# Second half of the FFN-input FP4 quantisation for the last batch moved from VectorE to GpSimd, helpers made local to the GpSimd program, schedule constants moved to the top of the file

A Trainium2 kernel in raw Bass, reviewed for correctness before it was run.

## The reference

~~~python
import numpy as np
import jax
import jax.numpy as jnp
def _softmax(x, axis=-1):
    return jax.nn.softmax(x, axis=axis)
def _gelu(x):
    return jax.nn.gelu(x, approximate=True)
def _silu(x):
    return jax.nn.silu(x)
def _sigmoid(x):
    return jax.nn.sigmoid(x)
def _layernorm(x, axis=-1, eps=1e-05):
    m = jnp.mean(x, axis=axis, keepdims=True)
    v = jnp.var(x, axis=axis, keepdims=True)
    return (x - m) / jnp.sqrt(v + eps)
def _scatter_add(tgt, idx, src, axis=0):
    return tgt.at[idx].add(src)
def _segment_sum(src, seg, n):
    return jax.ops.segment_sum(src, seg, n)
kernel_name = 'mk_decoder_preln_d1_seqx_r8_9c7a1d'
def setup_inputs(seed: int=0):
    np.random.seed(seed)
    _w = jnp.asarray
    def _rec_inputs():
        import jax
        import jax.numpy as jnp
        _rk = jax.random.key(seed)
        x = -0.0002928 + 1 * jax.random.normal(jax.random.fold_in(_rk, 1), (4, 512, 128), jnp.float32)
        _lenS = 512 - jax.random.randint(jax.random.fold_in(_rk, 7), (4,), 0, max(1, 512 // 4) + 1, jnp.int32)
        _lenS2 = 32 - jax.random.randint(jax.random.fold_in(_rk, 8), (4,), 0, max(1, 32 // 4) + 1, jnp.int32)
        _ctx_768P = jax.random.normal(jax.random.fold_in(_rk, 11), (4, 16, 96), jnp.float32)
        _ctx_768c = jax.random.dirichlet(jax.random.fold_in(_rk, 511), 0.3 * jnp.ones((16,), jnp.float32), (4, 32))
        _ctx_768t = jnp.einsum('bsk,bkd->bsd', _ctx_768c, _ctx_768P)
        _ctx_768t = _ctx_768t * jax.lax.rsqrt(jnp.mean(jnp.square(_ctx_768t)) + 1e-12) * 0.953939
        ctx_768 = 2.09791e-05 + 1.00001 * (_ctx_768t + 0.3 * jax.random.normal(jax.random.fold_in(_rk, 611), (4, 32, 96), jnp.float32))
        return (x, ctx_768)
    x, ctx_768 = _rec_inputs()
    def _L0_attn_setup():
        import jax, jax.numpy as jnp
        import numpy as np
        D_MODEL = 128
        N_HEADS = 16
        HEAD_DIM = D_MODEL // N_HEADS
        KV_LATENT = 32
        LN_EPS = 1e-05
        def apply_rope(x):
            b, h, t, d = x.shape
            half = d // 2
            pos = jnp.arange(t, dtype=x.dtype)[:, None]
            inv_freq = 1.0 / 10000.0 ** (jnp.arange(half, dtype=x.dtype) / half)
            angles = pos * inv_freq[None, :]
            sin = jnp.sin(angles)[None, None]
            cos = jnp.cos(angles)[None, None]
            x1, x2 = (x[..., :half], x[..., half:])
            return jnp.concatenate([x1 * cos - x2 * sin, x1 * sin + x2 * cos], axis=-1)
        key = jax.random.key(seed)
        ks = jax.random.split(key, 6)
        d, L = (D_MODEL, KV_LATENT)
        s = 1.0 / np.sqrt(d)
        sl = 1.0 / np.sqrt(L)
        return {'x': jax.random.normal(ks[0], (2, 256, d), dtype=jnp.float32), 'W_q': jax.random.uniform(ks[1], (d, d), jnp.float32, -s, s), 'W_dkv': jax.random.uniform(ks[2], (d, L), jnp.float32, -s, s), 'W_uk': jax.random.uniform(ks[3], (L, d), jnp.float32, -sl, sl), 'W_uv': jax.random.uniform(ks[4], (L, d), jnp.float32, -sl, sl), 'W_o': jax.random.uniform(ks[5], (d, d), jnp.float32, -s, s), 'ln_gamma': jnp.ones((L,), jnp.float32), 'ln_beta': jnp.zeros((L,), jnp.float32)}
    _L0_attn_all = _L0_attn_setup()
    _L0_attn_in = {k: v for k, v in _L0_attn_all.items() if k in ('W_q', 'W_dkv', 'W_uk', 'W_uv', 'W_o', 'ln_gamma', 'ln_beta')}
    del _L0_attn_all
    def _L0_xattn_setup():
        import jax, jax.numpy as jnp
        import numpy as np
        H = 8
        D = 64
        SCALE = D ** (-0.5)
        key = jax.random.key(seed)
        ks = jax.random.split(key, 7)
        B, Nq, Nkv = (2, 256, 256)
        Cq, Ck, I = (128, 96, H * D)
        return {'x': jax.random.normal(ks[0], (B, Nq, Cq), jnp.float32), 'context': jax.random.normal(ks[1], (B, Nkv, Ck), jnp.float32), 'Wq': jax.random.normal(ks[2], (Cq, I), jnp.float32) * Cq ** (-0.5), 'Wk': jax.random.normal(ks[3], (Ck, I), jnp.float32) * Ck ** (-0.5), 'Wv': jax.random.normal(ks[4], (Ck, I), jnp.float32) * Ck ** (-0.5), 'Wo': jax.random.normal(ks[5], (I, Cq), jnp.float32) * I ** (-0.5), 'bo': jnp.zeros((Cq,), jnp.float32)}
    _L0_xattn_all = _L0_xattn_setup()
    _L0_xattn_in = {k: v for k, v in _L0_xattn_all.items() if k in ('Wq', 'Wk', 'Wv', 'Wo', 'bo')}
    del _L0_xattn_all
    def _L0_ffn_setup():
        import jax, jax.numpy as jnp
        import numpy as np
        BLOCK = 16
        _GRID = jnp.array([0.0, 0.5, 1.0, 1.5, 2.0, 3.0, 4.0, 6.0], dtype=jnp.float32)
        _MID = jnp.array([0.25, 0.75, 1.25, 1.75, 2.5, 3.5, 5.0], dtype=jnp.float32)
        def fp4_quant_dequant(x):
            shape = x.shape
            xb = x.reshape(shape[:-1] + (shape[-1] // BLOCK, BLOCK))
            scale = jnp.max(jnp.abs(xb), axis=-1, keepdims=True) / 6.0
            scale = jnp.maximum(scale, jnp.float32(1e-12))
            xn = xb / scale
            idx = jnp.searchsorted(_MID, jnp.abs(xn))
            q = _GRID[idx] * jnp.sign(xn) * scale
            return q.reshape(shape)
        def fp4_linear(x, w):
            xq = fp4_quant_dequant(x)
            wq = fp4_quant_dequant(w)
            return jnp.einsum('bsk,nk->bsn', xq, wq)
        key = jax.random.key(seed)
        k1, k2, k3, k4 = jax.random.split(key, 4)
        H, I = (128, 352)
        x = jax.random.normal(k1, (4, 512, H), dtype=jnp.float32)
        w_gate = jax.random.normal(k2, (I, H), dtype=jnp.float32) * 0.02
        w_up = jax.random.normal(k3, (I, H), dtype=jnp.float32) * 0.02
        w_down = jax.random.normal(k4, (H, I), dtype=jnp.float32) * 0.02
        return {'x': x, 'w_gate': w_gate, 'w_up': w_up, 'w_down': w_down}
    _L0_ffn_all = _L0_ffn_setup()
    _L0_ffn_in = {k: v for k, v in _L0_ffn_all.items() if k in ('w_gate', 'w_up', 'w_down')}
    del _L0_ffn_all
    return {'x': x, 'ctx_768': ctx_768, 'L0_attn_W_q': _L0_attn_in['W_q'], 'L0_attn_W_dkv': _L0_attn_in['W_dkv'], 'L0_attn_W_uk': _L0_attn_in['W_uk'], 'L0_attn_W_uv': _L0_attn_in['W_uv'], 'L0_attn_W_o': _L0_attn_in['W_o'], 'L0_attn_ln_gamma': _L0_attn_in['ln_gamma'], 'L0_attn_ln_beta': _L0_attn_in['ln_beta'], 'L0_xattn_Wq': _L0_xattn_in['Wq'], 'L0_xattn_Wk': _L0_xattn_in['Wk'], 'L0_xattn_Wv': _L0_xattn_in['Wv'], 'L0_xattn_Wo': _L0_xattn_in['Wo'], 'L0_xattn_bo': _L0_xattn_in['bo'], 'L0_ffn_w_gate': _L0_ffn_in['w_gate'], 'L0_ffn_w_up': _L0_ffn_in['w_up'], 'L0_ffn_w_down': _L0_ffn_in['w_down']}
def reference(x, ctx_768, L0_attn_W_q, L0_attn_W_dkv, L0_attn_W_uk, L0_attn_W_uv, L0_attn_W_o, L0_attn_ln_gamma, L0_attn_ln_beta, L0_xattn_Wq, L0_xattn_Wk, L0_xattn_Wv, L0_xattn_Wo, L0_xattn_bo, L0_ffn_w_gate, L0_ffn_w_up, L0_ffn_w_down):
    import jax
    import jax.numpy as jnp
    def _L0_attn_ref(x, W_q, W_dkv, W_uk, W_uv, W_o, ln_gamma, ln_beta):
        import jax, jax.numpy as jnp
        import numpy as np
        D_MODEL = 128
        N_HEADS = 16
        HEAD_DIM = D_MODEL // N_HEADS
        KV_LATENT = 32
        LN_EPS = 1e-05
        def apply_rope(x):
            b, h, t, d = x.shape
            half = d // 2
            pos = jnp.arange(t, dtype=x.dtype)[:, None]
            inv_freq = 1.0 / 10000.0 ** (jnp.arange(half, dtype=x.dtype) / half)
            angles = pos * inv_freq[None, :]
            sin = jnp.sin(angles)[None, None]
            cos = jnp.cos(angles)[None, None]
            x1, x2 = (x[..., :half], x[..., half:])
            return jnp.concatenate([x1 * cos - x2 * sin, x1 * sin + x2 * cos], axis=-1)
        b, t, _ = x.shape
        q = (x @ W_q).reshape(b, t, N_HEADS, HEAD_DIM).transpose(0, 2, 1, 3)
        lat = x @ W_dkv
        mu = jnp.mean(lat, axis=-1, keepdims=True)
        var = jnp.mean(jnp.square(lat - mu), axis=-1, keepdims=True)
        lat = (lat - mu) * jax.lax.rsqrt(var + LN_EPS) * ln_gamma + ln_beta
        k = (lat @ W_uk).reshape(b, t, N_HEADS, HEAD_DIM).transpose(0, 2, 1, 3)
        v = (lat @ W_uv).reshape(b, t, N_HEADS, HEAD_DIM).transpose(0, 2, 1, 3)
        q = apply_rope(q)
        k = apply_rope(k)
        scores = jnp.einsum('bhqd,bhkd->bhqk', q, k) / jnp.sqrt(jnp.float32(HEAD_DIM))
        causal = jnp.tril(jnp.ones((t, t), dtype=bool))
        scores = jnp.where(causal[None, None], scores, -jnp.inf)
        attn = jax.nn.softmax(scores, axis=-1)
        out = jnp.einsum('bhqk,bhkd->bhqd', attn, v)
        out = out.transpose(0, 2, 1, 3).reshape(b, t, D_MODEL)
        return out @ W_o
    def _L0_xattn_ref(x, context, Wq, Wk, Wv, Wo, bo):
        import jax, jax.numpy as jnp
        import numpy as np
        H = 8
        D = 64
        SCALE = D ** (-0.5)
        B, Nq, _ = x.shape
        Nkv = context.shape[1]
        q = (x @ Wq).reshape(B, Nq, H, D)
        k = (context @ Wk).reshape(B, Nkv, H, D)
        v = (context @ Wv).reshape(B, Nkv, H, D)
        sim = jnp.einsum('bihd,bjhd->bhij', q, k) * SCALE
        attn = jax.nn.softmax(sim, axis=-1)
        out = jnp.einsum('bhij,bjhd->bihd', attn, v).reshape(B, Nq, H * D)
        return out @ Wo + bo
    def _L0_ffn_ref(x, w_gate, w_up, w_down):
        import jax, jax.numpy as jnp
        import numpy as np
        BLOCK = 16
        _GRID = jnp.array([0.0, 0.5, 1.0, 1.5, 2.0, 3.0, 4.0, 6.0], dtype=jnp.float32)
        _MID = jnp.array([0.25, 0.75, 1.25, 1.75, 2.5, 3.5, 5.0], dtype=jnp.float32)
        def fp4_quant_dequant(x):
            shape = x.shape
            xb = x.reshape(shape[:-1] + (shape[-1] // BLOCK, BLOCK))
            scale = jnp.max(jnp.abs(xb), axis=-1, keepdims=True) / 6.0
            scale = jnp.maximum(scale, jnp.float32(1e-12))
            xn = xb / scale
            idx = jnp.searchsorted(_MID, jnp.abs(xn))
            q = _GRID[idx] * jnp.sign(xn) * scale
            return q.reshape(shape)
        def fp4_linear(x, w):
            xq = fp4_quant_dequant(x)
            wq = fp4_quant_dequant(w)
            return jnp.einsum('bsk,nk->bsn', xq, wq)
        gate = fp4_linear(x, w_gate)
        y = fp4_linear(x, w_up)
        h = jax.nn.silu(gate) * y
        return fp4_linear(h, w_down)
    x = x + _L0_attn_ref(_layernorm(x, axis=-1), L0_attn_W_q, L0_attn_W_dkv, L0_attn_W_uk, L0_attn_W_uv, L0_attn_W_o, L0_attn_ln_gamma, L0_attn_ln_beta)
    x = x + _L0_xattn_ref(_layernorm(x, axis=-1), ctx_768, L0_xattn_Wq, L0_xattn_Wk, L0_xattn_Wv, L0_xattn_Wo, L0_xattn_bo)
    x = x + _L0_ffn_ref(_layernorm(x, axis=-1), L0_ffn_w_gate, L0_ffn_w_up, L0_ffn_w_down)
    return x
_drawn_inputs = setup_inputs
def setup_inputs(seed=0):
    import zlib
    import numpy as np
    out = dict(_drawn_inputs(seed))
    spreads = {'L0_attn_ln_gamma': (1.0, 0.6), 'L0_attn_ln_beta': (0.0, 0.1), 'L0_xattn_bo': (0.0, 0.1)}
    factors = {'L0_attn_W_q': 2.886,
     'L0_attn_W_uk': 2.991,
     'L0_ffn_w_gate': 6.585,
     'L0_ffn_w_up': 6.374,
     'L0_ffn_w_down': 6.398}
    for name, (base, spread) in spreads.items():
        noise = np.random.default_rng([zlib.crc32(name.encode()), seed]).standard_normal(out[name].shape)
        drawn = base * np.exp(spread * noise) if base else spread * noise
        out[name] = jnp.asarray(drawn.astype(out[name].dtype))
    for name, factor in factors.items():
        out[name] = (out[name] * factor).astype(out[name].dtype)
    return out
~~~

## The kernel before

This version passed the check below.

Parts that the change does not touch are left out, as marked.

~~~python
import concourse.bass as bass
from concourse import mybir
from contextlib import ExitStack
B, S, DM = 4, 512, 128
P = 128
NT = S // P
H, HD = 16, 8
LAT = 32
NG, GH = 4, 4
XH, XD, XK, CW = 8, 64, 32, 96
XI = XH * XD
FF = 352
BLK = 16
FFB = FF // BLK
WALL = 3 * P + 3 * P + FF
R = 4
RX = R + 1
G2 = 2
EPS = 1e-5
SCALE = float(HD) ** -0.5
XSCALE = float(XD) ** -0.5
ROUND = 1.5 * 2.0 ** 22
BIT_DOWN = 1.0 - 2.0 ** -24
NEG = -1.0e30
SPLIT = 6 * HD
Q_PARTS = [(0, 3), (0, 2), (0, 1)]
K_PARTS = [(0, 0, 0), (1, 1), (2,)]
OFF = [0, 512, 1024, 896]
def decoder_layer(nc, x, ctx_768, L0_attn_W_q, L0_attn_W_dkv, L0_attn_W_uk, L0_attn_W_uv, L0_attn_W_o,
                  L0_attn_ln_gamma, L0_attn_ln_beta, L0_xattn_Wq, L0_xattn_Wk, L0_xattn_Wv, L0_xattn_Wo,
                  L0_xattn_bo, L0_ffn_w_gate, L0_ffn_w_up, L0_ffn_w_down, rope_cos, rope_sin, out0):
    f32, bf16, i32 = mybir.dt.float32, mybir.dt.bfloat16, mybir.dt.int32
    ALU, ACT, AX = mybir.AluOpType, mybir.ActivationFunctionType, mybir.AxisListType
    parts_dram = nc.dram_tensor("parts_dram", (2, 6, H * HD, S), bf16).ap()
    ctx = ExitStack()
    with ctx:
        def sb(name, shape, dt=f32):
            return ctx.enter_context(nc.sbuf_tensor(name, shape, dt))
        def pb(name, cols=512, dt=f32):
            return ctx.enter_context(nc.psum_tensor(name, [P, cols], dt))
        space = sb("space", [P, SPACE])
        used = {"early": 0, "late": 0}
        def carve(user, shape):
            size = 1
            for d in shape[1:]:
                size *= d
            at = used[user]
            used[user] += size
            assert used[user] <= SPACE
            ap = space[0:shape[0], at:at + size]
            if len(shape) == 3:
                return ap.rearrange("p (a b) -> p a b", a=shape[1])
            if len(shape) == 4:
                return ap.rearrange("p (a b c) -> p a b c", a=shape[1], b=shape[2])
            return ap
        def early(shape):
            return carve("early", shape)
        def late(shape):
            return carve("late", shape)
        def sem(name):
            return ctx.enter_context(nc.semaphore(name))
# ... lines 62 to 72 left out
        sin = sb("sin", [P, S])
        context = early([B * XK, CW])
        contextT = early([CW, B * XK])
        kx = early([P, 2, XI // P, B * XK])
# ... lines 77 to 163 left out
        def bank_of(k, side):
            return side if k < LAST else 2 + k % NT
        names = """va_ready consts_ready zeros_ready attn_w_loaded ffn_w_loaded xattn_w_loaded
            w_sorted w_max w_scale w_recip w_norm w_clamp w_exp w_sum w_round w_dq w_tr w_evac
            set_mm set_evac stats1_d mv1_d var1_d rstd1_d xn_d xnT_mm xnT_d lat_mm lat_d statsl_d mvl_d varl_d
            rstdl_d latn_d latT_mm latT_d rope_mm cos_d swapped_d turned_d roped_d high_d rest_d mid_d low_d v_mm va_d
# ... lines 170 to 172 left out
            sim_mm xmax_d xsh_d xexp_d xden_d xrden_d xprob_d xprobT_mm xprobT_d xo_mm x2_d
            stats3_d mv3_d var3_d rstd3_d xn3_d maxx_d scalex_d recipx_d normx_d clampx_d expx_d sumx_d roundx_d dqx_d
            dqxT_mm dqxT_d gate_mm tanh_d gated_d up_mm hid_d maxh_d scaleh_d reciph_d normh_d clamph_d exph_d
            sumh_d roundh_d dqh_d dqhT_mm dqhT_d down_mm outr_d""".split()
        s = {n: sem(n) for n in names}
        x_loaded = [sem(f"x_loaded{b}") for b in range(B)]
        stored = [sem(f"stored{t}") for t in range(NT)]
        def wait(eng, name, value):
            if not isinstance(value, int):
                eng.wait_ge(s[name], value)
                eng.nop(nofuse=True)
            elif value > 0:
                eng.wait_ge(s[name], value)
        def blocks(ap):
            return ap.rearrange("p (a c) -> p a c", c=BLK)
        def spread(ap, n):
            return ap.unsqueeze(2).to_broadcast([P, ap.shape[1], n])
        def rope_sum(eng, ops, b, side):
            n = 2 * b + side
            wait(eng, "turned_d", n + 1)
            ops.tensor_tensor(roped[:, side, :], turned[:, side, 0, :], turned[:, side, 1, :], ALU.add)\
                .then_inc(s["roped_d"], 1)
        def part_rest(eng, ops, b, side):
            n = 2 * b + side
            wait(eng, "high_d", n + 1)
            ops.tensor_tensor(rest[:, side, :], roped[:, side, :], parts[:, side, 0, :], ALU.subtract)\
                .then_inc(s["rest_d"], 1)
        def part_low(eng, ops, b, side):
            n = 2 * b + side
            wait(eng, "mid_d", n + 1)
            ops.tensor_tensor(parts[:, side, 2, :], rest[:, side, :], parts[:, side, 1, :], ALU.subtract)\
                .then_inc(s["low_d"], 1)
        def finish_fp4(eng, ops, norm, expo, scale, dst, sum_name, round_name, dq_name, n):
            wait(eng, sum_name, n + 1)
            ops.tensor_tensor(norm, norm, expo, ALU.subtract).then_inc(s[round_name], 1)
            wait(eng, round_name, n + 1)
            ops.tensor_tensor(blocks(dst), blocks(norm), spread(scale, BLK), ALU.mult).then_inc(s[dq_name], 1)
        def finish_x(eng, ops, k):
            r = k % R
            wait(eng, "dqxT_mm", k - R + 1)
            finish_fp4(eng, ops, normx[:, r, :], expx[:, r, :], scalex[:, r, :], dqx[:, r, :], "sumx_d", "roundx_d",
                       "dqx_d", k)
        block = ctx.enter_context(nc.Block())
        def in_range(k):
            return 0 <= k < NSLOT
        def row_work(n, u):
            work = []
            for k in range(B * NT):
                first = 10 * (k + 5) if k < LAST else 10 * (LAST + 5) - LEAD + STAGGER * (k - LAST)
                at = 10 * n + u - first
                if 0 <= at < 40:
                    work.append(("abcd"[at // 10], k, at % 10))
            return sorted(work, key=lambda w: ("dcab".index(w[0]), w[1]))
        @block.sync
        def _(sp):
            def load_x(b):
                sp.dma_start(xin[:, b, :, :], x[b].rearrange("(t p) n -> p t n", p=P)).then_inc(x_loaded[b], 16)
            def store_parts(b, side):
                wait(sp, "low_d", 2 * b + side + 1)
                for half in range(2):
                    wait(sp, ("q_half", "k_half")[side] + str(half), 16 * b)
                at = 0
                for n, lot in enumerate((Q_PARTS, K_PARTS)[side]):
                    width = 3 - n
                    dst = parts_dram[side, at:at + width].rearrange("a p n -> p a n")
                    if side == 0:
                        src = parts[:, side, 0:width, :]
                    else:
                        src = parts[:, side, n:n + 1, :].to_broadcast([P, width, S])
                    sp.dma_start(dst, src).then_inc(s["parts_stored" + str(side)], 16)
                    at += width
            def load_stacks(b, half):
                wait(sp, "st_mm", 10 * (NG * b - 2 + 2 * half))
                hh = slice(8 * half, 8 * half + 8)
                if b == 0:
# ... lines 248 to 253 left out
            def place_max(n):
                wait(sp, "nrows_d", n + 1)
                h = GH * (n % NG)
                sp.dma_start(qs[SPLIT:SPLIT + 2, h:h + GH, :], nrows[:, :]).then_inc(s["nrows_placed"], 16)
            def store(k):
# ... lines 259 to 267 left out
            for dst, src in ((context[:, :], ctx_768.rearrange("b k c -> (b k) c")), (xwq[:, :], L0_xattn_Wq),
                             (xwk[:, :], L0_xattn_Wk), (xwv[:, :], L0_xattn_Wv),
                             (xwo[:, :, :], L0_xattn_Wo.rearrange("(c p) n -> p c n", p=P)),
                             (bo[:, :], L0_xattn_bo.rearrange("(a n) -> a n", a=1).to_broadcast([P, DM]))):
                sp.dma_start(dst, src).then_inc(s["xattn_w_loaded"], 16)
            store_parts(0, 0)
            store_parts(0, 1)
            for half in range(2):
                load_stacks(0, half)
            for at, src in ((0, L0_ffn_w_gate), (3 * P, L0_ffn_w_up)):
                sp.dma_start(wraw[:, at:at + 2 * P].rearrange("p (c k) -> p c k", c=2),
                             src[0:2 * P].rearrange("(c p) k -> p c k", p=P)).then_inc(s["ffn_w_loaded"], 16)
                sp.dma_start(wraw[0:FF - 2 * P, at + 2 * P:at + 3 * P], src[2 * P:FF]).then_inc(s["ffn_w_loaded"], 16)
            sp.dma_start(wraw[:, 6 * P:WALL], L0_ffn_w_down).then_inc(s["ffn_w_loaded"], 16)
            for b in range(1, B):
                load_x(b)
# ... lines 284 to 299 left out
        def _(pool):
            g = nc.gpsimd
            g.memset(wuk_in[:, :], 0.0)
            g.memset(wuv[:, :], 0.0)
            g.memset(wraw[:, :], 0.0).then_inc(s["zeros_ready"], 1)
            g.memset(halfneg[:, :], -0.5)
            g.memset(ident[:, :], 0.0)
            g.memset(identb[:, :], 0.0)
            g.memset(causal[:, :], 0.0).then_inc(s["consts_ready"], 1)
            pool.wait_ge(s["consts_ready"], 1)
            for m in (ident, identb):
                g.affine_select(out=m[:, :], in_=m[:, :], compare_op=ALU.not_equal, fill=1.0, base=0,
                                pattern=[[-1, P]], channel_multiplier=1)
            g.affine_select(out=causal[:, :], in_=causal[:, :], compare_op=ALU.is_ge, fill=NEG, base=0,
                            pattern=[[-1, P]], channel_multiplier=1)
            g.memset(latT[:, :], 0.0).then_inc(s["consts_ready"], 1)
            def rstd_of(mv, var, rstd, name, sl, n):
                wait(pool, "mv" + name, n + 1)
                g.tensor_scalar(var[:, sl], mv[:, sl, 1], EPS, None, ALU.add).then_inc(s["var" + name], 1)
                wait(pool, "var" + name, n + 1)
                g.tensor_tensor(rstd[:, sl], var[:, sl], halfneg[:, sl], ALU.pow).then_inc(s["rstd" + name], 1)
            def mask_probs(n, pair):
                wait(pool, "probs_d", 10 * n + 5 * pair + 5)
                for j in range(NT):
                    m = probs[n % 2][:, 2 * pair:2 * pair + 2, OFF[j]:OFF[j] + P]
                    last = g.affine_select(out=m, in_=m, compare_op=ALU.is_ge, fill=0.0, base=0,
                                           pattern=[[0, 2], [1, P]], channel_multiplier=-1)
                last.then_inc(s["masked_d"], 1)
            def stage_a(k, u):
                r = k % R
                if u == 5:
                    rstd_of(mv2, var2, rstd2, "2_d", slice(r, r + 1), k)
                    wait(pool, "x1_d", k + 1)
                    wait(pool, "x2_d", k - RX + 1)
                    g.tensor_tensor(x1b[:, k % RX, :], x1[:, r, :], bo[:, :], ALU.add).then_inc(s["x1b_d"], 1)
            def stage_b(k, u):
                r = k % R
                if u == 4:
                    wait(pool, "xrden_d", k + 1)
                    wait(pool, "xprobT_mm", k - R + 1)
                    g.tensor_tensor(xprob[:, r, :].rearrange("p (h k) -> p h k", k=XK), xexp[:, r, :, :],
                                    spread(xrden[:, r, :], XK), ALU.mult).then_inc(s["xprob_d"], 1)
                if u == 7:
                    rstd_of(mv3, var3, rstd3, "3_d", slice(r, r + 1), k)
                if u == 9:
                    wait(pool, "recipx_d", k + 1)
                    wait(pool, "dqx_d", k - R + 1)
                    g.tensor_tensor(blocks(normx[:, r, :]), blocks(xn3[:, r, :]), spread(recipx[:, r, :], BLK),
                                    ALU.mult).then_inc(s["normx_d"], 1)
            def stage_c(k, u):
                r = k % R
                if u == 0 and k < LAST:
                    finish_x(pool, g, k)
                if u == 7:
                    wait(pool, "reciph_d", k + 1)
                    g.tensor_tensor(blocks(tanh[:, r, :]), blocks(hid[:, r, :]), spread(reciph[:, r, :], BLK),
                                    ALU.mult).then_inc(s["normh_d"], 1)
                if u == 9:
                    finish_fp4(pool, g, tanh[:, r, :], gated[:, r, :], scaleh[:, r, :], hid[:, r, :], "sumh_d", "roundh_d",
                               "dqh_d", k)
            def project(b, g_, u):
                if (g_, u) == WHEN["rstd"]:
                    rstd_of(mv1, var1, rstd1, "1_d", slice(0, NT), b)
                if (g_, u) == WHEN["lat_rstd"]:
                    rstd_of(mvl, varl, rstdl, "l_d", slice(0, NT), b)
                if (g_, u) == WHEN["sum0"]:
                    rope_sum(pool, g, b, 0)
                if (g_, u) == WHEN["rest0"]:
                    part_rest(pool, g, b, 0)
                if (g_, u) == WHEN["sum1"]:
                    rope_sum(pool, g, b, 1)
                if (g_, u) == WHEN["low0"]:
                    part_low(pool, g, b, 0)
                if (g_, u) == WHEN["rest1"]:
                    part_rest(pool, g, b, 1)
                if (g_, u) == WHEN["low1"]:
                    part_low(pool, g, b, 1)
            def set_up(n, u):
                if (n, u) == (0, 6):
                    pool.wait_ge(s["w_recip"], 1)
                    g.tensor_tensor(blocks(wnorm[:, :]), blocks(wraw[:, :]), spread(wrecip[:, :], BLK), ALU.mult)\
                        .then_inc(s["w_norm"], 1)
                if (n, u) == (1, 2):
                    finish_fp4(pool, g, wnorm[:, :], wexp[:, :], wscale[:, :], wraw[:, :], "w_sum", "w_round", "w_dq", 0)
            project(0, *WHEN["rstd"])
            pool.wait_ge(s["rstd1_d"], 1)
            g.memset(ks[32:SPLIT + 2, :, :], 1.0).then_inc(s["consts_ready"], 1)
            pool.wait_ge(s["consts_ready"], 3)
            project(0, *WHEN["lat_rstd"])
            g.memset(kx[:, :, :, :], 0.0)
            g.memset(vx[:, :, :, :], 0.0).then_inc(s["consts_ready"], 1)
            stages = {"a": stage_a, "b": stage_b, "c": stage_c}
            for n in range(NSLOT + 5):
                b, g_ = n // NG, n % NG
                for u in range(10):
                    for stage, k, step in row_work(n, u):
                        if stage in stages:
                            stages[stage](k, step)
                    if b < B - 1:
                        project(b + 1, g_, u)
                    if b == 0:
                        set_up(n, u)
                    if in_range(n) and u in (5, 9):
                        mask_probs(n, u // 9)
        @block.scalar
        def _(act):
            def copy(dst, src, scale=1.0):
                return nc.scalar.activation(dst, src, ACT.Copy, scale=scale)
            for dst, src in ((gamma[:, :], L0_attn_ln_gamma.rearrange("(p a) -> p a", a=1)),
                             (beta[:, :], L0_attn_ln_beta.rearrange("(p a) -> p a", a=1)),
                             (cos[:, :], rope_cos), (sin[:, :], rope_sin), (wo[:, :], L0_attn_W_o)):
                act.dma_start(dst, src).then_inc(s["attn_w_loaded"], 16)
            def high_part(b, side):
                n = 2 * b + side
# ... lines 414 to 420 left out
            def project(b, g, u):
                if (g, u) == WHEN["xnT"]:
                    act.wait_ge(s["xnT_mm"], b + 1)
                    copy(xnT[:, :], misc[0][:, :]).then_inc(s["xnT_d"], 1)
                if (g, u) == WHEN["lat"]:
                    act.wait_ge(s["lat_mm"], b + 1)
                    wait(act, "latn_d", b)
                    copy(lat[:, :, :], misc[0][:, 0:NT * LAT].rearrange("p (t l) -> p t l", l=LAT))\
                        .then_inc(s["lat_d"], 1)
                if (g, u) == WHEN["latT"]:
                    act.wait_ge(s["latT_mm"], b + 1)
                    wait(act, "v_mm", b)
                    nc.scalar.activation(latT[0:LAT, :], misc[0][0:LAT, :], ACT.Identity, bias=beta[:, :],
                                         scale=gamma[:, :]).then_inc(s["latT_d"], 1)
                for side in range(2):
                    if (g, u) == WHEN[f"swap{side}"]:
                        act.wait_ge(s["cos_d"], 2 * b + side + 1)
                        wait(act, "low_d", 2 * b + side - 1)
                        copy(turned[0:P // 2, side, 1, :], banks[MX_BANK][P // 2:P, :])
                        copy(turned[P // 2:P, side, 1, :], banks[MX_BANK][0:P // 2, :]).then_inc(s["swapped_d"], 1)
                if (g, u) == WHEN["high0"]:
                    high_part(b, 0)
# ... lines 443 to 448 left out
            def values_in(b):
                act.wait_ge(s["v_mm"], b + 1)
                wait(act, "pv_mm", NG * b)
                copy(va[:, :, :, 0:HD], misc[0][:, :].rearrange("p (t h d) -> p t h d", t=NT, d=HD))\
                    .then_inc(s["va_d"], 1)
            def set_up(step):
# ... lines 455 to 458 left out
                elif step in (1, 2):
                    src = m[:, :].rearrange("p (c k) -> p c k", c=XI // P)
                    dst = (kx, vx)[step - 1]
                    copy(dst[0:XD, 0, :, :], src[0:XD])
                    copy(dst[XD:P, 1, :, :], src[XD:P]).then_inc(s["set_evac"], 1)
                elif step == 3:
                    copy(xwqT[:, :, :], m[:, :].rearrange("p (c k) -> p c k", c=XI // P)).then_inc(s["set_evac"], 1)
# ... lines 466 to 472 left out
                elif step in (8, 9):
                    copy(wguT[:, step - 8, :], m[:, 0:FF]).then_inc(s["set_evac"], 1)
                else:
                    copy(wdT[:, 0:2, :], m[:, 0:2 * P].rearrange("p (c n) -> p c n", c=2))
                    copy(wdT[0:FF - 2 * P, 2, :], m[0:FF - 2 * P, 2 * P:3 * P]).then_inc(s["set_evac"], 1)
            def exp_unit(n, u):
                act.wait_ge(s["st_mm"], 10 * n + u + 1)
# ... lines 480 to 486 left out
                else:
                    dst = probs[n % 2][:, 2 * pair:2 * pair + 2, 1024:1280]
                    src = bank[:, :].rearrange("p (h q) -> p h q", h=2)
                nc.scalar.activation(dst, src, ACT.Exp, scale=SCALE).then_inc(s["probs_d"], 1)
            def max_rows(n):
                act.wait_ge(s["nrows_mm"], n + 1)
                wait(act, "nrows_placed", 16 * n)
                copy(nrows[:, :], banks[MX_BANK + 2][0:2 * GH, 0:S // 2].bitcast(bf16)).then_inc(s["nrows_d"], 1)
            def values_out(n):
                act.wait_ge(s["pv_mm"], n + 1)
# ... lines 497 to 518 left out
            def stage_c(k, u):
                r = k % R
                if u == 3:
                    act.wait_ge(s["dqxT_mm"], k + 1)
                    wait(act, "up_mm", k - R + 1)
                    copy(dqxT[:, r, :], banks[bank_of(k, 1)][:, 0:P]).then_inc(s["dqxT_d"], 1)
# ... lines 525 to 567 left out
        def _(dve):
            v = nc.vector
            def row_stats(src, stats, mv, name, tiles, n, places=None):
                for t, at in zip(tiles, places or tiles):
                    last = v.bn_stats(stats[:, t, :], src[:, at, :])
                last.then_inc(s["stats" + name], 1)
                wait(dve, "stats" + name, n + 1)
                for t in tiles:
                    last = v.bn_aggr(mv[:, t, :], stats[:, t, :])
                last.then_inc(s["mv" + name], 1)
            def norm_rows(src, dst, mv, rstd, name, tiles, n, done, places=None):
                wait(dve, "rstd" + name, n + 1)
                for t, at in zip(tiles, places or tiles):
                    last = v.tensor_scalar(dst[:, t, :], src[:, at, :], mv[:, t, 0:1], rstd[:, t:t + 1],
                                           ALU.subtract, ALU.mult)
                last.then_inc(s[done], 1)
            def block_scale(src, scale, recip, max_name, scale_name, recip_name, n):
                v.tensor_reduce(scale, blocks(src), axis=AX.X, op=ALU.max, apply_absolute_value=True)\
                    .then_inc(s[max_name], 1)
                wait(dve, max_name, n + 1)
                v.tensor_scalar(scale, scale, 1.0 / 6.0, 1e-12, ALU.mult, ALU.max).then_inc(s[scale_name], 1)
                wait(dve, scale_name, n + 1)
                v.reciprocal(recip, scale).then_inc(s[recip_name], 1)
            def round_fp4(norm, expo, norm_name, exp_name, clamp_name, sum_name, n):
                wait(dve, norm_name, n + 1)
                v.tensor_scalar(expo.bitcast(i32), norm.bitcast(i32), 0x7F800000, None, ALU.bitwise_and)\
                    .then_inc(s[exp_name], 1)
                wait(dve, exp_name, n + 1)
                v.tensor_scalar(expo, expo, 1.0, ROUND, ALU.max, ALU.mult).then_inc(s[clamp_name], 1)
                wait(dve, clamp_name, n + 1)
                v.scalar_tensor_tensor(norm, norm, BIT_DOWN, expo, ALU.mult, ALU.add).then_inc(s[sum_name], 1)
            def turn_cos(b, side):
                n = 2 * b + side
# ... lines 601 to 653 left out
            def normalise(n):
# ... lines 655 to 662 left out
                v.tensor_tensor(att[:, b % G2, :, GH * g:GH * g + GH, :], o[:, :, :, 0:HD],
                                total.to_broadcast([P, NT, GH, HD]), ALU.mult).then_inc(s["att_d"], 1)
            def stage_a(k, u):
                r = k % R
# ... lines 667 to 676 left out
            def stage_b(k, u):
                r = k % R
                if u == 1:
                    dve.wait_ge(s["sim_mm"], k + 1)
                    sim = banks[bank_of(k, 0)][:, 0:XH * XK].rearrange("p (h k) -> p h k", k=XK)
                    v.tensor_reduce(xmax[:, r, :], sim, axis=AX.X, op=ALU.max).then_inc(s["xmax_d"], 1)
                    dve.wait_ge(s["xmax_d"], k + 1)
                    wait(dve, "xexp_d", k - R + 1)
                    v.tensor_tensor(xsh[:, r, :, :], sim, spread(xmax[:, r, :], XK), ALU.subtract)\
                        .then_inc(s["xsh_d"], 1)
                if u == 3:
                    dve.wait_ge(s["xexp_d"], k + 1)
                    v.tensor_reduce(xden[:, r, :], xexp[:, r, :, :], axis=AX.X, op=ALU.add).then_inc(s["xden_d"], 1)
                    dve.wait_ge(s["xden_d"], k + 1)
                    wait(dve, "xprob_d", k - R + 1)
                    v.reciprocal(xrden[:, r, :], xden[:, r, :]).then_inc(s["xrden_d"], 1)
                if u == 7:
                    dve.wait_ge(s["xo_mm"], k + 1)
                    dve.wait_ge(s["x1b_d"], k + 1)
                    wait(dve, "outr_d", k - RX + 1)
                    v.tensor_tensor(x2[:, k % RX, :], banks[bank_of(k, 0)][:, 0:DM], x1b[:, k % RX, :], ALU.add).then_inc(s["x2_d"], 1)
                    dve.wait_ge(s["x2_d"], k + 1)
                    row_stats(x2, stats3, mv3, "3_d", [r], k, [k % RX])
                if u == 9:
                    wait(dve, "normx_d", k - R + 1)
                    norm_rows(x2, xn3, mv3, rstd3, "3_d", [r], k, "xn3_d", [k % RX])
                    wait(dve, "xn3_d", k + 1)
                    wait(dve, "dqx_d", k - R + 1)
                    block_scale(xn3[:, r, :], scalex[:, r, :], recipx[:, r, :], "maxx_d", "scalex_d", "recipx_d", k)
            def stage_c(k, u):
                r = k % R
                if u == 0:
                    wait(dve, "roundx_d", k - R + 1)
                    round_fp4(normx[:, r, :], expx[:, r, :], "normx_d", "expx_d", "clampx_d", "sumx_d", k)
                    if k >= LAST:
                        finish_x(dve, v, k)
                if u == 5:
                    dve.wait_ge(s["tanh_d"], k + 1)
                    wait(dve, "roundh_d", k - R + 1)
                    v.scalar_tensor_tensor(gated[:, r, :], tanh[:, r, :], 1.0, banks[bank_of(k, 1)][:, 0:FF], ALU.add, ALU.mult)\
                        .then_inc(s["gated_d"], 1)
                if u == 6:
                    dve.wait_ge(s["up_mm"], k + 1)
                    wait(dve, "dqhT_mm", k - R + 1)
                    v.scalar_tensor_tensor(hid[:, r, :], gated[:, r, :], 0.5, banks[bank_of(k, 1)][:, 0:FF], ALU.mult, ALU.mult)\
                        .then_inc(s["hid_d"], 1)
                    dve.wait_ge(s["hid_d"], k + 1)
                    wait(dve, "dqh_d", k - R + 1)
                    block_scale(hid[:, r, :], scaleh[:, r, :], reciph[:, r, :], "maxh_d", "scaleh_d", "reciph_d", k)
                if u == 8:
                    round_fp4(tanh[:, r, :], gated[:, r, :], "normh_d", "exph_d", "clamph_d", "sumh_d", k)
            def stage_d(k, u):
                if u == 2:
                    dve.wait_ge(s["down_mm"], k + 1)
                    if k >= NT:
                        dve.wait_ge(stored[k % NT], 16 * (k // NT))
                    v.tensor_tensor(outr[:, k % NT, :], banks[bank_of(k, 1)][:, 0:DM], x2[:, k % RX, :], ALU.add)\
                        .then_inc(s["outr_d"], 1)
            project(0, *WHEN["stats"])
            project(0, *WHEN["xn"])
            v.memset(va[:, :, :, :], 0.0).then_inc(s["va_ready"], 1)
            dve.wait_ge(s["va_ready"], 1)
            v.memset(va[:, :, :, HD:HD + 1], 1.0).then_inc(s["va_ready"], 1)
            dve.wait_ge(s["attn_w_loaded"], 16 * 9)
            sorted_weights()
            for name in ("lat_stats", "cos0", "latn", "sin0"):
                project(0, *WHEN[name])
            rope_sum(dve, v, 0, 0)
            project(0, *WHEN["cos1"])
            part_rest(dve, v, 0, 0)
            project(0, *WHEN["sin1"])
            rope_sum(dve, v, 0, 1)
            part_low(dve, v, 0, 0)
# ... lines 750 to 774 left out
        def _(pe):
# ... lines 776 to 815 left out
            def set_up(step):
                if step == 0:
                    pe.wait_ge(s["xattn_w_loaded"], 16 * 6)
                if step == 8:
                    pe.wait_ge(s["w_dq"], 1)
                wait(pe, "set_evac", step)
                m = claim(0, "set_evac", step + 1)
# ... lines 823 to 889 left out
            def values(n, j):
                if j == 0:
                    pe.wait_ge(s["masked_d"], 2 * (n + 1))
                    pe.wait_ge(s["va_d"], n // NG + 1)
                    claim(PV_BANK, "oT_d", n + 1)
                for i in range(GH):
# ... lines 896 to 906 left out
            def stage_a(k, u):
                r, b, t = k % R, k // NT, k % NT
                if u == 2:
                    pe.wait_ge(s["att_d"], NG * (b + 1))
                    m = claim(bank_of(k, 0), "attT_d", k + 1)
                    tr(m[:, 0:P], att[:, b % G2, t, :, :].rearrange("p h d -> p (h d)"), ident[:, :])\
# ... lines 913 to 941 left out
            def stage_c(k, u):
                r = k % R
                if u == 3:
                    pe.wait_ge(s["dqx_d"], k + 1)
                    m = claim(bank_of(k, 1), "dqxT_d", k + 1)
                    tr(m[:, 0:P], dqx[:, r, :], ident[:, :]).then_inc(s["dqxT_mm"], 1)
                if u == 4:
                    pe.wait_ge(s["dqxT_d"], k + 1)
                    m = claim(bank_of(k, 1), "gated_d", k + 1)
                    mm(m[:, 0:FF], dqxT[:, r, :], wguT[:, 0, :], start=True, stop=True).then_inc(s["gate_mm"], 1)
                if u == 6:
                    m = claim(bank_of(k, 1), "hid_d", k + 1)
                    mm(m[:, 0:FF], dqxT[:, r, :], wguT[:, 1, :], start=True, stop=True).then_inc(s["up_mm"], 1)
            def stage_d(k, u):
                if u == 1:
# ... lines 957 to 962 left out
                if u == 2:
                    pe.wait_ge(s["dqhT_d"], k + 1)
                    m = claim(bank_of(k, 1), "outr_d", k + 1)
                    for c in range(3):
                        w = min(P, FF - c * P)
                        last = mm(m[:, 0:DM], dqhT[0:w, k % R, c * P:(c + 1) * P], wdT[0:w, c, :],
                                  start=(c == 0), stop=(c == 2))
                    last.then_inc(s["down_mm"], 1)
            pe.wait_ge(s["consts_ready"], 2)
            project(0, *WHEN["xnT"])
            pe.wait_ge(s["attn_w_loaded"], 16 * 9)
            project(0, *WHEN["lat"])
            pe.wait_ge(s["w_sorted"], 1)
            for name in ("cos0", "latT", "cos1"):
                project(0, *WHEN[name])
            values_in(0)
# ... lines 979 to 981 left out
            for m in range(3):
                max_unit(1, m)
            stages = {"a": stage_a, "b": stage_b, "c": stage_c, "d": stage_d}
            for n in range(NSLOT + 5):
                b, g = n // NG, n % NG
                for u in range(10):
                    if in_range(n):
                        score_unit(n, u)
                    if u == MAX_ROWS and in_range(n + 1):
                        max_rows(n + 1)
                    for stage, k, step in row_work(n, u):
                        stages[stage](k, step)
                    if b < B - 1:
                        project(b + 1, g, u)
                    if 0 < b < B and (g, u) == (0, VALUES_IN):
                        values_in(b)
                    if (n, u) in SET_UP:
                        set_up(SET_UP.index((n, u)))
                    for ahead, m in MAX_STEPS[u]:
                        if in_range(n + 1 + ahead):
                            max_unit(n + 1 + ahead, m)
                    if in_range(n - 1):
                        for j in range(NT):
                            if u == value_steps(n - 1)[j]:
                                values(n - 1, j)
                    if in_range(n - 1) and u == value_steps(n - 1)[5]:
                        values_turned(n - 1)
NSLOT = B * NG
STAGGER = 2
LEAD = 6
LAST = (B - 1) * NT
SPACE = 2 * RX * P + R * (9 * P + 4 * XH * XK + 3 * FF + 3 * P)
MAX_STEPS = [((0, 3), (0, 4)), ((0, 5),), ((0, 6),), ((0, 7), (0, 8)), ((0, 9),), ((0, 10), (0, 11)), (), (),
             ((1, 0), (1, 1)), ((1, 2),)]
MAX_PARTS, MAX_ROWS = 6, 7
WHEN = {"stats": (0, 0), "rstd": (0, 0), "xn": (0, 2), "xnT": (0, 3), "lat": (0, 6), "lat_stats": (0, 8),
        "lat_rstd": (0, 8), "latn": (1, 0), "latT": (1, 3),
        "cos0": (0, 7), "swap0": (0, 8), "sin0": (0, 9), "cos1": (1, 6), "swap1": (1, 7), "sin1": (1, 8),
        "sum0": (1, 0), "high0": (1, 1), "rest0": (1, 2), "mid0": (1, 4), "low0": (1, 5),
        "sum1": (1, 8), "high1": (1, 9), "rest1": (1, 9), "mid1": (2, 0), "low1": (2, 0)}
MX_BANK, PV_BANK = 4, 7
VALUES_IN = 8
def value_steps(n):
    return (2, 4, 5, 7, 8, 9) if n < NSLOT - 1 else (0, 1, 2, 3, 3, 4)
SET_UP = [(0, 1), (0, 4), (0, 8), (1, 1), (1, 4), (1, 8), (2, 3), (2, 6), (3, 3), (3, 6), (3, 8)]
MAX_UNITS = [(3, 0, 1), (3, 1, 1), (3, 2, 1), (3, 3, 1), (2, 0, 1), (2, 1, 1), (2, 2, 1), (2, 3, 1),
             (1, 0, 2), (1, 2, 2), (0, 0, 2), (0, 2, 2)]
_INS = ['x', 'ctx_768', 'L0_attn_W_q', 'L0_attn_W_dkv', 'L0_attn_W_uk', 'L0_attn_W_uv', 'L0_attn_W_o',
        'L0_attn_ln_gamma', 'L0_attn_ln_beta', 'L0_xattn_Wq', 'L0_xattn_Wk', 'L0_xattn_Wv', 'L0_xattn_Wo',
        'L0_xattn_bo', 'L0_ffn_w_gate', 'L0_ffn_w_up', 'L0_ffn_w_down']
def rope_tables():
    import numpy as np
    half = HD // 2
    inv_freq = (np.float32(1.0) / np.power(np.float32(10000.0), np.arange(half, dtype=np.float32) / np.float32(half)))
    angles = np.arange(S, dtype=np.float32)[None, :] * inv_freq.astype(np.float32)[:, None]
    rows = np.arange(H * HD) // H % half
    sign = np.where(np.arange(H * HD) < H * half, -1, 1).astype(np.float32)[:, None]
    return np.cos(angles).astype(np.float32)[rows], sign * np.sin(angles).astype(np.float32)[rows]
def kernel(**inputs):
    import numpy as _np
    import concourse.bacc as _bacc
    from concourse import mybir as _mybir
    from concourse.bass_utils import run_bass_kernel_spmd as _run
    nc = _bacc.Bacc("TRN2", target_bir_lowering=False, num_devices=1)
    arrays, args = {}, {}
    cos, sin = rope_tables()
    for name, a in [(n, inputs[n]) for n in _INS] + [("rope_cos", cos), ("rope_sin", sin)]:
        a = _np.ascontiguousarray(a)
        arrays[f"in_{name}"] = a
        args[name] = nc.dram_tensor(f"in_{name}", a.shape, _mybir.dt.from_np(a.dtype), kind="ExternalInput").ap()
    args["out0"] = nc.dram_tensor("out_0", (B, S, DM), _mybir.dt.float32, kind="ExternalOutput").ap()
    decoder_layer(nc, **args)
    r = _run(nc, [arrays], core_ids=[0])
    return r.results[0]["out_0"]
~~~

## The change

The two closing operations of the FP4 rounding of the FFN input (`norm - expo`, then the multiply by the block scale) now run on GpSimd for all 16 row tiles. Previously VectorE took the tiles with `k >= LAST`. With one engine left to serve, `finish_fp4` becomes a local helper of the GpSimd program and `finish_x` is written out inside `stage_c`. The schedule constants move above `decoder_layer` with unchanged values.

~~~diff
--- before.py
+++ after.py
@@ -25,8 +25,28 @@
 SPLIT = 6 * HD
 Q_PARTS = [(0, 3), (0, 2), (0, 1)]
 K_PARTS = [(0, 0, 0), (1, 1), (2,)]
 OFF = [0, 512, 1024, 896]
+MX_BANK, PV_BANK = 4, 7
+NSLOT = B * NG
+STAGGER = 2
+LEAD = 6
+LAST = (B - 1) * NT
+SPACE = 2 * RX * P + R * (9 * P + 4 * XH * XK + 3 * FF + 3 * P)
+MAX_STEPS = [((0, 3), (0, 4)), ((0, 5),), ((0, 6),), ((0, 7), (0, 8)), ((0, 9),), ((0, 10), (0, 11)), (), (),
+             ((1, 0), (1, 1)), ((1, 2),)]
+MAX_PARTS, MAX_ROWS = 6, 7
+WHEN = {"stats": (0, 0), "rstd": (0, 0), "xn": (0, 2), "xnT": (0, 3), "lat": (0, 6), "lat_stats": (0, 8),
+        "lat_rstd": (0, 8), "latn": (1, 0), "latT": (1, 3),
+        "cos0": (0, 7), "swap0": (0, 8), "sin0": (0, 9), "cos1": (1, 6), "swap1": (1, 7), "sin1": (1, 8),
+        "sum0": (1, 0), "high0": (1, 1), "rest0": (1, 2), "mid0": (1, 4), "low0": (1, 5),
+        "sum1": (1, 8), "high1": (1, 9), "rest1": (1, 9), "mid1": (2, 0), "low1": (2, 0)}
+VALUES_IN = 8
+def value_steps(n):
+    return (2, 4, 5, 7, 8, 9) if n < NSLOT - 1 else (0, 1, 2, 3, 3, 4)
+SET_UP = [(0, 1), (0, 4), (0, 8), (1, 1), (1, 4), (1, 8), (2, 3), (2, 6), (3, 3), (3, 6), (3, 8)]
+MAX_UNITS = [(3, 0, 1), (3, 1, 1), (3, 2, 1), (3, 3, 1), (2, 0, 1), (2, 1, 1), (2, 2, 1), (2, 3, 1),
+             (1, 0, 2), (1, 2, 2), (0, 0, 2), (0, 2, 2)]
 def decoder_layer(nc, x, ctx_768, L0_attn_W_q, L0_attn_W_dkv, L0_attn_W_uk, L0_attn_W_uv, L0_attn_W_o,
                   L0_attn_ln_gamma, L0_attn_ln_beta, L0_xattn_Wq, L0_xattn_Wk, L0_xattn_Wv, L0_xattn_Wo,
                   L0_xattn_bo, L0_ffn_w_gate, L0_ffn_w_up, L0_ffn_w_down, rope_cos, rope_sin, out0):
     f32, bf16, i32 = mybir.dt.float32, mybir.dt.bfloat16, mybir.dt.int32
@@ -201,18 +221,8 @@
             n = 2 * b + side
             wait(eng, "mid_d", n + 1)
             ops.tensor_tensor(parts[:, side, 2, :], rest[:, side, :], parts[:, side, 1, :], ALU.subtract)\
                 .then_inc(s["low_d"], 1)
-        def finish_fp4(eng, ops, norm, expo, scale, dst, sum_name, round_name, dq_name, n):
-            wait(eng, sum_name, n + 1)
-            ops.tensor_tensor(norm, norm, expo, ALU.subtract).then_inc(s[round_name], 1)
-            wait(eng, round_name, n + 1)
-            ops.tensor_tensor(blocks(dst), blocks(norm), spread(scale, BLK), ALU.mult).then_inc(s[dq_name], 1)
-        def finish_x(eng, ops, k):
-            r = k % R
-            wait(eng, "dqxT_mm", k - R + 1)
-            finish_fp4(eng, ops, normx[:, r, :], expx[:, r, :], scalex[:, r, :], dqx[:, r, :], "sumx_d", "roundx_d",
-                       "dqx_d", k)
         block = ctx.enter_context(nc.Block())
         def in_range(k):
             return 0 <= k < NSLOT
         def row_work(n, u):
@@ -345,18 +355,25 @@
                     wait(pool, "recipx_d", k + 1)
                     wait(pool, "dqx_d", k - R + 1)
                     g.tensor_tensor(blocks(normx[:, r, :]), blocks(xn3[:, r, :]), spread(recipx[:, r, :], BLK),
                                     ALU.mult).then_inc(s["normx_d"], 1)
+            def finish_fp4(norm, expo, scale, dst, sum_name, round_name, dq_name, n):
+                wait(pool, sum_name, n + 1)
+                g.tensor_tensor(norm, norm, expo, ALU.subtract).then_inc(s[round_name], 1)
+                wait(pool, round_name, n + 1)
+                g.tensor_tensor(blocks(dst), blocks(norm), spread(scale, BLK), ALU.mult).then_inc(s[dq_name], 1)
             def stage_c(k, u):
                 r = k % R
-                if u == 0 and k < LAST:
-                    finish_x(pool, g, k)
+                if u == 0:
+                    wait(pool, "dqxT_mm", k - R + 1)
+                    finish_fp4(normx[:, r, :], expx[:, r, :], scalex[:, r, :], dqx[:, r, :], "sumx_d", "roundx_d",
+                               "dqx_d", k)
                 if u == 7:
                     wait(pool, "reciph_d", k + 1)
                     g.tensor_tensor(blocks(tanh[:, r, :]), blocks(hid[:, r, :]), spread(reciph[:, r, :], BLK),
                                     ALU.mult).then_inc(s["normh_d"], 1)
                 if u == 9:
-                    finish_fp4(pool, g, tanh[:, r, :], gated[:, r, :], scaleh[:, r, :], hid[:, r, :], "sumh_d", "roundh_d",
+                    finish_fp4(tanh[:, r, :], gated[:, r, :], scaleh[:, r, :], hid[:, r, :], "sumh_d", "roundh_d",
                                "dqh_d", k)
             def project(b, g_, u):
                 if (g_, u) == WHEN["rstd"]:
                     rstd_of(mv1, var1, rstd1, "1_d", slice(0, NT), b)
@@ -379,9 +396,9 @@
                     pool.wait_ge(s["w_recip"], 1)
                     g.tensor_tensor(blocks(wnorm[:, :]), blocks(wraw[:, :]), spread(wrecip[:, :], BLK), ALU.mult)\
                         .then_inc(s["w_norm"], 1)
                 if (n, u) == (1, 2):
-                    finish_fp4(pool, g, wnorm[:, :], wexp[:, :], wscale[:, :], wraw[:, :], "w_sum", "w_round", "w_dq", 0)
+                    finish_fp4(wnorm[:, :], wexp[:, :], wscale[:, :], wraw[:, :], "w_sum", "w_round", "w_dq", 0)
             project(0, *WHEN["rstd"])
             pool.wait_ge(s["rstd1_d"], 1)
             g.memset(ks[32:SPLIT + 2, :, :], 1.0).then_inc(s["consts_ready"], 1)
             pool.wait_ge(s["consts_ready"], 3)
@@ -707,10 +724,8 @@
                 r = k % R
                 if u == 0:
                     wait(dve, "roundx_d", k - R + 1)
                     round_fp4(normx[:, r, :], expx[:, r, :], "normx_d", "expx_d", "clampx_d", "sumx_d", k)
-                    if k >= LAST:
-                        finish_x(dve, v, k)
                 if u == 5:
                     dve.wait_ge(s["tanh_d"], k + 1)
                     wait(dve, "roundh_d", k - R + 1)
                     v.scalar_tensor_tensor(gated[:, r, :], tanh[:, r, :], 1.0, banks[bank_of(k, 1)][:, 0:FF], ALU.add, ALU.mult)\
@@ -1005,28 +1020,8 @@
                             if u == value_steps(n - 1)[j]:
                                 values(n - 1, j)
                     if in_range(n - 1) and u == value_steps(n - 1)[5]:
                         values_turned(n - 1)
-NSLOT = B * NG
-STAGGER = 2
-LEAD = 6
-LAST = (B - 1) * NT
-SPACE = 2 * RX * P + R * (9 * P + 4 * XH * XK + 3 * FF + 3 * P)
-MAX_STEPS = [((0, 3), (0, 4)), ((0, 5),), ((0, 6),), ((0, 7), (0, 8)), ((0, 9),), ((0, 10), (0, 11)), (), (),
-             ((1, 0), (1, 1)), ((1, 2),)]
-MAX_PARTS, MAX_ROWS = 6, 7
-WHEN = {"stats": (0, 0), "rstd": (0, 0), "xn": (0, 2), "xnT": (0, 3), "lat": (0, 6), "lat_stats": (0, 8),
-        "lat_rstd": (0, 8), "latn": (1, 0), "latT": (1, 3),
-        "cos0": (0, 7), "swap0": (0, 8), "sin0": (0, 9), "cos1": (1, 6), "swap1": (1, 7), "sin1": (1, 8),
-        "sum0": (1, 0), "high0": (1, 1), "rest0": (1, 2), "mid0": (1, 4), "low0": (1, 5),
-        "sum1": (1, 8), "high1": (1, 9), "rest1": (1, 9), "mid1": (2, 0), "low1": (2, 0)}
-MX_BANK, PV_BANK = 4, 7
-VALUES_IN = 8
-def value_steps(n):
-    return (2, 4, 5, 7, 8, 9) if n < NSLOT - 1 else (0, 1, 2, 3, 3, 4)
-SET_UP = [(0, 1), (0, 4), (0, 8), (1, 1), (1, 4), (1, 8), (2, 3), (2, 6), (3, 3), (3, 6), (3, 8)]
-MAX_UNITS = [(3, 0, 1), (3, 1, 1), (3, 2, 1), (3, 3, 1), (2, 0, 1), (2, 1, 1), (2, 2, 1), (2, 3, 1),
-             (1, 0, 2), (1, 2, 2), (0, 0, 2), (0, 2, 2)]
 _INS = ['x', 'ctx_768', 'L0_attn_W_q', 'L0_attn_W_dkv', 'L0_attn_W_uk', 'L0_attn_W_uv', 'L0_attn_W_o',
         'L0_attn_ln_gamma', 'L0_attn_ln_beta', 'L0_xattn_Wq', 'L0_xattn_Wk', 'L0_xattn_Wv', 'L0_xattn_Wo',
         'L0_xattn_bo', 'L0_ffn_w_gate', 'L0_ffn_w_up', 'L0_ffn_w_down']
 def rope_tables():
~~~

## The check

The check is the build for the chip, then a run in the instruction-level simulator with its race detector on. The run must end, and the outputs must be finite and agree with the reference within bounds. The ways it can end:

A. it passes
B. a data race: two accesses to the same memory (SBUF, PSUM or DRAM) that nothing orders, a PSUM bank conflict among them
C. a semaphore race: a wait that different increments can meet, or an increment or clear that is not ordered with a wait and can change what the wait sees
D. deadlock or hang: instructions wait on each other for ever, whether the build finds the cycle, the simulator stops, or the run times out
E. NaN or inf turns up in an output or on the way
F. wrong values: finite, but they differ from the reference by more than the check allows
G. a read of memory that was never written or still holds another tile's data, or an access out of bounds
H. the build refuses the kernel: no space, an operand or instruction that the hardware rules do not allow, or a check of the builder such as low-precision accumulation
I. the chip stops the program with an error

## The review, before the run

**Names and constants.** Every constant removed at the bottom reappears at the top: `NSLOT`, `STAGGER`, `LEAD`, `LAST`, `SPACE`, `MAX_STEPS`, `MAX_PARTS`, `MAX_ROWS`, `WHEN`, `MX_BANK`, `PV_BANK`, `VALUES_IN`, `value_steps`, `SET_UP`, `MAX_UNITS`. They use only `B`, `NG`, `NT`, `RX`, `R`, `P`, `XH`, `XK` and `FF`, all set earlier. `finish_fp4` is defined before any call in the GpSimd body, and all three visible call sites have the new signature. A stale `finish_x` or `finish_fp4` in an omitted line would be a NameError, but the visible calls cover every quantised tensor (weights, x, hid).

**Semaphore counts.** `roundx_d` and `dqx_d` now get 16 increments each, all from GpSimd in order of `k`. Before, GpSimd gave 12 and VectorE 4. Waits still ask for `k + 1` or `k - R + 1`, so no wait can be met by another tile's increment. A mixed-engine counter has gone, which lowers the semaphore risk.

**Ordering of the moved operations, k = 12..15.**
- `normx` and `expx`: VectorE writes them in `round_fp4`. The last write carries `sumx_d`, and GpSimd waits for it with `wait(pool, sum_name, n + 1)`. The clamp that writes `expx` was itself awaited through `clampx_d` before the sum.
- `scalex`: awaited by VectorE through `scalex_d` before the reciprocal, so it precedes `sumx_d`.
- `normx` read after write on GpSimd: `wait(pool, round_name, n + 1)` stands between the two operations.
- `dqx[:, r, :]`: the old reader is the transpose of `k - R`, covered by `wait(pool, "dqxT_mm", k - R + 1)`. The new reader waits with `pe.wait_ge(s["dqx_d"], k + 1)`.
- Reuse: tiles 12..15 have no `k + R` successor. Their own reuse of the `normx`, `expx` and `scalex` slots of tiles 8..11 waits on counts that GpSimd already produced before the change.

**Ordering VectorE may have lost.** VectorE no longer waits on `dqxT_mm`, `sumx_d` or `roundx_d` inside `finish_x`. Its later writes have their own guards: `gated` waits on `roundh_d`, `hid` on `dqhT_mm`, and `expx` on `roundx_d`. These already sufficed for `k < LAST`. For late tiles both sides share bank `2 + k % NT`, but TensorE still goes through `claim`, and `dqx_d` still follows VectorE's `sumx_d`, hence its earlier PSUM read for `x2`.

**Deadlock in the staggered tail.** This deserves the least trust. GpSimd now blocks at c0 of late tiles, and its queue is in order. The start steps are 160, 164, 166, 168 and 170 for `k` = 11..15.
- GpSimd b9 falls at 183, 185, 187, 189 for `k` = 12..15. c0 falls at 184, 186, 188, 190.
- VectorE c0 at the same step needs `normx_d` from GpSimd b9, one step earlier.
- Step 184: GpSimd runs c0(12), then b4(15). VectorE c0(12) needs nothing from b4(15).
- Step 186: VectorE runs c6(11), then c0(13). c6(11) needs `up_mm`, which does not depend on GpSimd's c0(13).
- Step 188: VectorE runs c8(11), then c0(14). c8 needs `normh_d` from GpSimd c7(11) at 187.
- Step 190: VectorE runs c6(12), then c0(15). c6(12) needs TensorE at 190, which needs `gated_d` from 189.
- TensorE c3 comes at 187, 189, 191, 193, three steps after the matching GpSimd c0.
- GpSimd c7(12) at 191 follows c0(15) and needs `reciph_d` from VectorE at 190.

Every wait points to an earlier step or to an acyclic pair within one step. `mask_probs` ends at step 159, before these tiles begin.

**Hardware rules and numerics.** The operands are SBUF fp32. The Trainium skill's GPSIMD page denies that engine PSUM, and none of these operands is in PSUM. The same instruction shapes already ran on GpSimd for `k < 12`, and the arithmetic is the same subtract and multiply. No new buffer or uninitialised read appears.

Chances: A 93%, B 2%, C 1%, D 2%, E 0.3%, F 0.5%, G 0.2%, H 0.8%, I 0.2%.

Forecast: A

## The result

The version passed the check.

## Which parts matter

Each of these was run through the same check:

- the change without its part at lines 205 to 214 (from `def finish_fp4(eng, ops, norm, expo, scale, dst, sum_name, round_name,`) of the kernel before: passed the check

## Why

The change adds no data flow. It gives GpSimd, for `k` = 12..15, the two operations it already ran for `k` = 0..11, under the same waits. Each handover is ordered by a printed line.

**Inputs of the moved subtract.** VectorE writes `expx` and `normx` in `round_fp4`, whose last instruction increments `sumx_d`. GpSimd starts behind `wait(pool, sum_name, n + 1)`. `scalex` is covered too: VectorE waits on `scale_name` before the reciprocal, and GpSimd's `normx` multiply waits on `recipx_d`. Without the `sumx_d` wait, GpSimd could subtract while VectorE was still adding (not run).

**Between the two moved operations.** `wait(pool, round_name, n + 1)` puts the subtract's completion before the multiply that reads `norm`.

**Output and reuse of `dqx`.** The previous reader of slot `r` is the transpose of `k - R`. `wait(pool, "dqxT_mm", k - R + 1)` came across when `finish_x` was written out in `stage_c`. It states the order directly. The printed lines also give it a second way: VectorE waits for `up_mm` of tile `k - R` at c6, before its own c0 of tile `k`, and TensorE and ScalarE reach that `up_mm` only after `dqxT_mm` of tile `k - R`. The next reader waits with `pe.wait_ge(s["dqx_d"], k + 1)`.

**Counts.** `roundx_d` and `dqx_d` still reach 16, now from one engine in order of `k`. Both halves of the edit had to go together. Had VectorE's call gone while GpSimd kept `k < LAST`, `dqx_d` would have stopped at 12, and TensorE's wait for 13 would never have been met (not run).

**The shared bank of late tiles.** `bank_of` gives both sides of a late tile the bank `2 + k % NT`. TensorE's transpose at c3 must follow VectorE's read of that bank for `x2`. VectorE waits on `x2_d` before its row statistics, and so before `sumx_d`. GpSimd follows `sumx_d`, and TensorE follows `dqx_d`. The order survives the move by this chain alone, whatever the left-out `claim` adds.

**Progress in the staggered tail.** GpSimd runs in order, so a blocked c0 now holds back later GpSimd work.
- The tiles 12..15 start at 164, 166, 168 and 170, so their c0 steps are 184, 186, 188 and 190.
- At 186, GpSimd's c0(13) waits for VectorE's c0(13), which stands behind VectorE's c6(11). That needs TensorE's `up_mm` for tile 11, for which no printed line needs GpSimd's c0(13).
- GpSimd's c7(11) at 187 is only delayed. Its consumer, VectorE's c8(11) at 188, comes after VectorE's c0(13) in code order.
- For the other three tiles VectorE's c0 also needs only earlier GpSimd work, as far as the printed lines show: c0(12) needs b9(12) at 183; c0(14) stands behind c8(11), which needs GpSimd's c7(11) at 187; c0(15) stands behind c6(12), whose `up_mm` needs GpSimd's c0(12) at 184 by way of `dqx_d`. The run ended, so no cycle exists in the lines left out either.

**Helpers and constants.** The full pass shows that no executed line needed the old shared helpers or the old place of the constants. The run that kept the shared `finish_fp4` and `finish_x` also passed. GpSimd's local definition hides the shared `finish_fp4`, and no visible line calls `finish_x`, so that part only removes unused code.

**Not settled.** The one run with a part left out concerns unused definitions. No run removes a single wait or isolates the change of engine, so which waits are strictly needed rests on reading. Nothing shown gives a time for either version.

## On a chip

The pass leaves speed open: by the Trainium skill's SBUF page, a VectorE instruction with two SBUF inputs and a GpSimd instruction that reads SBUF exclude each other on a shared port, so the moved operations may wait on a chip or make VectorE wait. That is a delay and not a change of value; no chip run or timing was shown.

## The review in hindsight

The forecast of A was right. The deciding step was to treat the late tiles as a new reach of code that already ran for `k < LAST`, and then to re-check each guard at the new indices: `sumx_d` in, `dqxT_mm` for slot reuse, `dqx_d` out. Counting the staggered start steps (160 for tile 11, then 164 to 170) and following the in-order GpSimd queue through steps 184 to 191 answered the question that copying the waits does not: whether blocking GpSimd earlier could close a loop.

Two places rest on less than the wording suggests. "TensorE still goes through `claim`" and "c6(12) needs TensorE at 190, which needs `gated_d` from 189" lean on a function whose body is not printed. For the shared bank the review also gave the chain through `sumx_d`, which is enough by itself. For the second, the run's ending shows that no cycle closed there; the wait on `gated_d` itself stays unprinted.

The review's caution about a stale `finish_x` in an omitted line could not be closed by reading alone. The full pass closes it.

## What to carry to other kernels

When work moves from one engine to another, list for each operand the last writer, the next reader and the previous user of the slot, and find the wait that orders each pair on the new engine. Check that every counter the moved work raises still receives the increments its waits count on: the guard removed on one side and the call deleted on the other must match. Then lay the in-order queue of the receiving engine out step by step, because a wait that is harmless at one spacing of tiles can hold back other work at a tighter one. Where the old engine's program order also protected a PSUM bank, look for a chain of semaphores that still does.
